# A change to a kernel

A Trainium2 kernel in Tile for eight cores. Each change is traced through the code before it is run; then its result is given, and at the end why.

## The inputs

From the reference program:

~~~python
kernel_name = 'mk_metaformer_d1_conv_nhwc512_r4_fe1062'
_drawn_inputs = setup_float32
def setup_float32(seed: int=0):
    np.random.seed(seed)
    _w = jnp.asarray
    def _rec_inputs():
        import jax
        import jax.numpy as jnp
        _gk = jax.random.key(0)
        x = -0.000125 + 0.9999 * jax.random.normal(jax.random.fold_in(_gk, 1), (16, 16, 16, 128), jnp.float32)
        return x
    x = _rec_inputs()
    def _L0_conv_setup():
        import jax, jax.numpy as jnp
        import numpy as np
        B, H, W, C = (16, 16, 16, 128)
        DIM, VDIM = (64, 64)
        key = jax.random.key(0)
        ks = jax.random.split(key, 5)
        s = 0.02
        return {'x': jax.random.normal(ks[0], (B, H, W, C), jnp.float32), 'Wq': jax.random.normal(ks[1], (C, DIM), jnp.float32) * s, 'bq': jnp.zeros((DIM,), jnp.float32), 'Wk': jax.random.normal(ks[2], (C, VDIM), jnp.float32) * s, 'bk': jnp.zeros((VDIM,), jnp.float32), 'Wv': jax.random.normal(ks[3], (C, VDIM), jnp.float32) * s, 'bv': jnp.zeros((VDIM,), jnp.float32), 'Wr': jax.random.normal(ks[4], (DIM, C), jnp.float32) * s, 'br': jnp.zeros((C,), jnp.float32)}
    _L0_conv_all = _L0_conv_setup()
    _L0_conv_in = {k: v for k, v in _L0_conv_all.items() if k in ('Wq', 'bq', 'Wk', 'bk', 'Wv', 'bv', 'Wr', 'br')}
    del _L0_conv_all
    def _L0_ffn_setup():
        import jax, jax.numpy as jnp
        import numpy as np
        NUM_EXPERTS = 8
        TOP_K = 2
        key = jax.random.key(0)
        ks = jax.random.split(key, 6)
        B, S, D, F, E = (2, 512, 128, 384, NUM_EXPERTS)
        scale = 0.02
        return {'x': jax.random.normal(ks[0], (B, S, D), dtype=jnp.float32), 'Wg': jax.random.normal(ks[1], (D, E), dtype=jnp.float32) * scale, 'W1': jax.random.normal(ks[2], (E, D, F), dtype=jnp.float32) * scale, 'W2': jax.random.normal(ks[3], (E, F, D), dtype=jnp.float32) * scale, 'W3': jax.random.normal(ks[4], (E, D, F), dtype=jnp.float32) * scale, 'b3': jax.random.normal(ks[5], (E, F), dtype=jnp.float32) * scale}
    _L0_ffn_all = _L0_ffn_setup()
    _L0_ffn_in = {k: v for k, v in _L0_ffn_all.items() if k in ('Wg', 'W1', 'W2', 'W3', 'b3')}
    del _L0_ffn_all
    return {'x': x, 'L0_conv_Wq': _L0_conv_in['Wq'], 'L0_conv_bq': _L0_conv_in['bq'], 'L0_conv_Wk': _L0_conv_in['Wk'], 'L0_conv_bk': _L0_conv_in['bk'], 'L0_conv_Wv': _L0_conv_in['Wv'], 'L0_conv_bv': _L0_conv_in['bv'], 'L0_conv_Wr': _L0_conv_in['Wr'], 'L0_conv_br': _L0_conv_in['br'], 'L0_ffn_Wg': _L0_ffn_in['Wg'], 'L0_ffn_W1': _L0_ffn_in['W1'], 'L0_ffn_W2': _L0_ffn_in['W2'], 'L0_ffn_W3': _L0_ffn_in['W3'], 'L0_ffn_b3': _L0_ffn_in['b3']}
def setup_float32(seed=0):
    import zlib
    import numpy as np
    out = dict(_drawn_inputs(seed))
    spreads = {'L0_conv_bq': (0.0, 0.8),
     'L0_conv_bk': (0.0, 0.8),
     'L0_conv_bv': (0.0, 0.8),
     'L0_conv_br': (0.0, 0.1)}
    factors = {'L0_conv_Wq': 8.0,
     'L0_conv_Wk': 8.0,
     'L0_conv_Wv': 8.0,
     'L0_conv_Wr': 8.0,
     'L0_ffn_Wg': 8.0,
     'L0_ffn_W1': 7.884,
     'L0_ffn_W2': 7.832,
     'L0_ffn_W3': 7.863,
     'L0_ffn_b3': 8.0}
    for name, (base, spread) in spreads.items():
        noise = np.random.default_rng([zlib.crc32(name.encode()), seed]).standard_normal(out[name].shape)
        drawn = base * np.exp(spread * noise) if base else spread * noise
        out[name] = jnp.asarray(drawn.astype(out[name].dtype))
    for name, factor in factors.items():
        out[name] = (out[name] * factor).astype(out[name].dtype)
    return out
def setup_inputs():
    return {k: jnp.asarray(v).astype(jnp.bfloat16) for k, v in setup_float32(0).items()}
~~~

## The kernel

This version passes the check below.

~~~python
import concourse.bass as bass
import concourse.tile as tile
from concourse import mybir
from concourse.masks import make_identity
BF = mybir.dt.bfloat16
F32 = mybir.dt.float32
ALU = mybir.AluOpType
ACTF = mybir.ActivationFunctionType
AX = mybir.AxisListType
NB = 2
TOK = 256
C = 128
DIM = 64
E = 8
F = 384
NF = 3
GC = 144
SENTINEL = 3.0e38
def input_shard_spec():
    return {"x": (("core_a", "core_b", "hbm"), None, None, None)}
def kernel(tc, ins, outs):
    nc = tc.nc
    out = outs[0]
    with (
        tc.sbuf_pool(name="const", bufs=1) as cp,
        tc.sbuf_pool(name="work", bufs=2) as wp,
        tc.sbuf_pool(name="moe", bufs=8) as mp,
        tc.psum_pool(name="acc", bufs=1) as accp,
        tc.psum_pool(name="hg", bufs=2) as hgp,
        tc.psum_pool(name="scr", bufs=1) as scp,
    ):
        x_sb = [cp.tile([128, 2, C], BF, name=f"x{b}") for b in range(NB)]
        wvk = cp.tile([128, 128], BF, name="wvk")
        wq = cp.tile([128, 128], BF, name="wq")
        rw = cp.tile([128, GC], BF, name="rw")
        wg = cp.tile([128, E], BF, name="wg")
        bq = cp.tile([128, 1], BF, name="bq")
        br = cp.tile([128, 1], BF, name="br")
        w1 = cp.tile([128, E, F], BF, name="w1")
        w3n = cp.tile([E, F], BF, name="w3n")
        w3p = cp.tile([128, E, F], BF, name="w3p")
        w2 = cp.tile([128, E, NF, C], BF, name="w2")
        def load_x(b):
            nc.sync.dma_start(
                out=x_sb[b][:],
                in_=ins["x"][b].rearrange("h w c -> (h w) c").rearrange("(p j) c -> p j c" if b == 0 else "(j p) c -> p j c", j=2),
            )
        def load_w(dst, src, e0):
            nc.sync.dma_start(out=dst[:, e0:e0 + 4], in_=src[e0:e0 + 4].rearrange("e d f -> d e f"))
        def load_w2(e0):
            nc.sync.dma_start(out=w2[:, e0:e0 + 4, :, :],
                              in_=ins["L0_ffn_W2"][e0:e0 + 4].rearrange("e (p j) d -> p e j d", j=NF))
        load_x(0)
        nc.sync.dma_start(out=wq[:, 0:DIM], in_=ins["L0_conv_Wq"][:, :])
        load_x(1)
        nc.sync.dma_start(out=rw[0:DIM, 0:128], in_=ins["L0_conv_Wr"][:, :])
        nc.sync.dma_start(out=wg[:], in_=ins["L0_ffn_Wg"][:, :])
        nc.sync.dma_start(out=wvk[:, 0:64], in_=ins["L0_conv_Wk"][:, :])
        nc.sync.dma_start(out=wvk[:, 64:128], in_=ins["L0_conv_Wv"][:, :])
        nc.sync.dma_start(out=br[:], in_=ins["L0_conv_br"][:].rearrange("(p o) -> p o", o=1))
        load_w(w3p, ins["L0_ffn_W3"], 0)
        def load_rest():
            load_w(w1, ins["L0_ffn_W1"], 4)
            load_w2(0)
            load_w2(4)
        def pair(shape, dt, name):
            return [cp.tile(shape, dt, name=f"{name}_{b}") for b in range(NB)]
        warm = cp.tile([1, 8], F32, name="warm")
        ident = cp.tile([128, 128], BF, name="ident")
        zero = cp.tile([128, 256], BF, name="zero")
        nhalf = cp.tile([128, 2], F32, name="nhalf")
        iw = cp.tile([128, 136], BF, name="iw")
        cent = cp.tile([128, 128], BF, name="cent")
        idh = cp.tile([128, 128], BF, name="idh")
        wglo = cp.tile([128, E], BF, name="wglo")
        wrT = cp.tile([128, 128], BF, name="wrT")
        wqT = cp.tile([128, 128], BF, name="wqT")
        wqr = cp.tile([128, GC], BF, name="wqr")
        acc = [accp.tile([128, 2, 136], F32, name=f"acc{b}") for b in range(NB)]
        st = pair([128, 2, 9], F32, "st")
        mv = pair([128, 2, 2], F32, "mv")
        rs = pair([128, 2], F32, "rs")
        xn = pair([128, 2, C], BF, "xn")
        xnT = pair([128, TOK], BF, "xnT")
        xT = pair([128, TOK], BF, "xT")
        nm = pair([128, 1], F32, "nm")
        ex = pair([128, TOK], BF, "ex")
        sm = pair([128, 1], F32, "sm")
        rv = pair([128, 1], F32, "rv")
        kx = pair([128, 3, 64], BF, "kx")
        xq = pair([128, 2, GC], BF, "xq")
        vm = pair([128, TOK], BF, "vm")
        m_sb = pair([128, GC], BF, "m_sb")
        st2 = pair([128, 2, 9], F32, "st2")
        mv2 = pair([128, 2, 2], F32, "mv2")
        rs2 = pair([128, 2], F32, "rs2")
        xt = pair([128, 2, C], BF, "xt")
        xtT = pair([128, 2, 128], BF, "xtT")
        xt1 = pair([128, 2, 128], BF, "xt1")
        lg = pair([128, 2, 8], F32, "lg")
        m8 = pair([128, 2, 8], F32, "m8")
        half = pair([128, 2], F32, "half")
        rep = pair([128, 2, 8], F32, "rep")
        nb = pair([128, 2], F32, "nb")
        nmr = pair([128, 2], F32, "nmr")
        th = pair([128, 2, 8], F32, "th")
        mask = pair([128, 2, 8], F32, "mask")
        cw = pair([128, 136], BF, "cw")
        cT = pair([8, 2, 128], BF, "cT")
        cb = pair([128, E, 2, 128], BF, "cb")
        xC = pair([128, E, 2, 128], BF, "xC")
        g_last = cp.tile([128, 4, 128], BF, name="g_last")
        P = {}
        small = [nc.vector, nc.gpsimd]
        def scr(b, shape, dt, name):
            return scp.tile(shape, dt, name=name, tag=f"scr{b}")
        def rstd(r, var):
            nc.gpsimd.tensor_tensor(r, var, nhalf[:, 0:r.shape[1]], op=ALU.pow)
        def set_eps(s, eps):
            nc.vector.memset(s[:, :, 6:8], 0.0)
            nc.vector.memset(s[:, :, 8:9], 128.0 * eps)
        def stats(b):
            for j in range(2):
                nc.vector.bn_stats(out=st[b][:, j, 0:6], in_=x_sb[b][:, j, :])
            for j in range(2):
                nc.vector.bn_aggr(out=mv[b][:, j, :], in_=st[b][:, j, :])
        def x_norm(b, j):
            nc.vector.tensor_scalar(
                xn[b][:, j, :], x_sb[b][:, j, :], mv[b][:, j, 0:1], rs[b][:, j:j + 1], op0=ALU.subtract, op1=ALU.mult)
        def x_transpose(b):
            pt = P["pt2", b] = hgp.tile([128, 2, 128], BF, name="pt2", tag="ph")
            for j in range(2):
                nc.tensor.transpose(pt[:, j, :], x_sb[b][:, j, :], ident[:])
        def xT_copy(b):
            nc.scalar.copy(xT[b][:], P["pt2", b][:].rearrange("p j t -> p (j t)"))
        def xn_transpose(b):
            pt = P["pt", b] = scr(b, [128, 2, 128], BF, "pt")
            for j in range(2):
                nc.tensor.transpose(pt[:, j, :], xn[b][:, j, :], ident[:])
        def xnT_copy(b):
            nc.vector.tensor_copy(xnT[b][:], P["pt", b][:].rearrange("p j t -> p (j t)"))
        def kv(b):
            pk = P["pk", b] = scr(b, [128, 512], F32, "pk")
            nc.tensor.matmul(pk[:, 0:TOK], lhsT=wvk[:], rhs=xnT[b][:], start=True, stop=True)
        def kv_max(b):
            nc.vector.tensor_reduce(nm[b][:], P["pk", b][:, 0:TOK], axis=AX.X, op=ALU.max, negate=True)
        def kv_exp(b):
            nc.scalar.activation(out=ex[b][:], in_=P["pk", b][:, 0:TOK], func=ACTF.Exp, bias=nm[b][:], scale=1.0, accum_out=sm[b][:])
        def k_transpose(b):
            pt = P["pt3", b] = scr(b, [128, 2, 128], BF, "pt3")
            for j in range(2):
                nc.tensor.transpose(pt[:, j, :], ex[b][:, j * 128:(j + 1) * 128], ident[:])
        def kx_copy(b):
            nc.vector.tensor_copy(kx[b][:, 0:2, :], P["pt3", b][:, :, 0:64])
        def kv_recip(b):
            nc.vector.reciprocal(rv[b][:], sm[b][:])
        def v_norm(b):
            small[b].tensor_scalar(vm[b][0:64, :], ex[b][64:128, :], rv[b][64:128, :], None, op0=ALU.mult)
        def q_mm(b):
            pq = P["pq", b]
            for j in range(2):
                nc.tensor.matmul(pq[:, j, :], lhsT=xnT[b][:, j * 128:(j + 1) * 128], rhs=wqr[:], start=False, stop=True, skip_group_check=True)
        def q_bias(b):
            pq = P["pq", b] = hgp.tile([128, 2, GC], F32, name="pq", tag="ph")
            nc.tensor.matmul(pq[:], lhsT=bq[:].to_broadcast([128, 128]), rhs=rw[:].unsqueeze(1).to_broadcast([128, 2, GC]),
                             start=True, stop=False, skip_group_check=True)
        def m_mm(b):
            P["pm", b] = scr(b, [128, 512], F32, "pm") if b == 0 else hgp.tile([128, 512], F32, name="pm", tag="ph")
            pm = P["pm", b]
            for j in range(2):
                nc.tensor.matmul(pm[:, 0:GC], lhsT=kx[b][:, j:j + 2, :].rearrange("p j k -> p (j k)"), rhs=xq[b][:, j, :], start=(j == 0), stop=(j == 1))
        def m_scale(b):
            if b == 0:
                nc.vector.tensor_scalar_mul(m_sb[b][:], P["pm", b][:, 0:GC], rv[b][:])
            else:
                nc.scalar.mul(m_sb[b][:], P["pm", b][:, 0:GC], rv[b][:])
        def acc_base(b):
            brb = br[:].to_broadcast([128, 128])
            kw = dict(stop=False, skip_group_check=True)
            nc.tensor.matmul(acc[b][:], lhsT=brb, rhs=iw[:].unsqueeze(1).to_broadcast([128, 2, 136]), start=True, **kw)
            nc.tensor.matmul(acc[b][:, :, 128:136], lhsT=brb, rhs=wglo[:].unsqueeze(1).to_broadcast([128, 2, 8]), start=False, **kw)
            for j in range(2):
                xTj = xT[b][:, j * 128:(j + 1) * 128]
                nc.tensor.matmul(acc[b][:, j, :], lhsT=xTj, rhs=iw[:], start=False, **kw)
                nc.tensor.matmul(acc[b][:, j, 128:136], lhsT=xTj, rhs=wglo[:], start=False, **kw)
        def acc_attn(b):
            for j in range(2):
                vj = vm[b][:, j * 128:(j + 1) * 128]
                nc.tensor.matmul(acc[b][:, j, :], lhsT=vj, rhs=m_sb[b][:, 0:136], start=False, stop=False, skip_group_check=True)
                nc.tensor.matmul(acc[b][:, j, 128:136], lhsT=vj, rhs=m_sb[b][:, 136:144], start=False, stop=True, skip_group_check=True)
        def prep_wg():
            ps = P["g0"] = hgp.tile([128, 512], F32, name="g0", tag="pg")
            nc.tensor.matmul(ps[:, 0:8], lhsT=cent[:], rhs=wg[:], start=True, stop=True)
        def prep_wg_copy():
            nc.vector.tensor_copy(iw[:, 128:136], P["g0"][:, 0:8])
            nc.vector.tensor_sub(wglo[:], P["g0"][:, 0:8], iw[:, 128:136])
        def prep_t():
            ps = hgp.tile([128, 512], BF, name="g2", tag="ph")
            nc.tensor.transpose(ps[:, 0:128], wq[:], ident[:])
            nc.scalar.copy(wqT[:], ps[:, 0:128])
        def prep_rt():
            ps = hgp.tile([128, 512], BF, name="g1", tag="ph")
            nc.tensor.transpose(ps[:, 0:128], rw[:, 0:128], ident[:])
            nc.scalar.copy(wrT[:], ps[:, 0:128])
        def prep_rg():
            ps = hgp.tile([128, 512], F32, name="g3", tag="pg")
            nc.tensor.matmul(ps[:, 0:8], lhsT=wrT[:], rhs=iw[:, 128:136], start=True, stop=False)
            nc.tensor.matmul(ps[:, 0:8], lhsT=wrT[:], rhs=wglo[:], start=False, stop=True)
            P["rg"] = ps
        def prep_rg_copy():
            ps = P["rg"]
            nc.vector.tensor_copy(rw[:, 128:136], ps[:, 0:8])
            nc.vector.tensor_sub(rw[:, 136:144], ps[:, 0:8], rw[:, 128:136])
        def prep_qr():
            ps = P["qr"] = hgp.tile([128, 512], F32, name="g4", tag="ph")
            nc.tensor.matmul(ps[:, 0:GC], lhsT=wqT[:], rhs=rw[:], start=True, stop=True)
        def prep_qr_copy():
            nc.scalar.copy(wqr[:], P["qr"][:, 0:GC])
        w3neg = tc.dram_tile([E * F], BF, name="w3neg")
        def w3_neg():
            nc.scalar.mul(w3n[:], w3n[:], -1.0)
            nc.sync.dma_start(out=w3neg[:].rearrange("(p f) -> p f", p=E), in_=w3n[:])
            load_w(w3p, ins["L0_ffn_W3"], 4)
            load_w(w1, ins["L0_ffn_W1"], 0)
        def w3_fold(e0):
            n = 4 * F
            nc.gpsimd.dma_start(out=w3p[0:127, e0:e0 + 4, :].rearrange("p e f -> p (e f)"),
                                in_=w3neg[e0 * F:e0 * F + n].rearrange("(o f) -> o f", o=1).to_broadcast([127, n]),
                                accum_op=ALU.add)
        def w3_bias():
            nc.sync.dma_start(out=w3p[127:128, :, :], in_=ins["L0_ffn_b3"].rearrange("e f -> (e f)").rearrange("(o e f) -> o e f", o=1, e=E))
        def pe_keep_busy(n, w=256):
            for _ in range(n):
                nc.tensor.matmul(acc[1][:].rearrange("p j c -> p (j c)")[:, 0:w], lhsT=zero[:, 0:128], rhs=zero[:, 0:w], start=True, stop=True)
        def ln_stats(b):
            for j in range(2):
                nc.vector.bn_stats(out=st2[b][:, j, 0:6], in_=acc[b][:, j, 0:128])
        def ln_aggr(b):
            for j in range(2):
                nc.vector.bn_aggr(out=mv2[b][:, j, :], in_=st2[b][:, j, :])
            for j in ((slice(0, 1), slice(1, 2)) if b == 0 else (slice(0, 2),)):
                rstd(rs2[b][:, j], mv2[b][:, j, 1])
        def gate_lg(b):
            (nc.vector.tensor_copy if b == 0 else nc.scalar.copy)(lg[b][:], acc[b][:, :, 128:136])
        def gate_top(b, part):
            if part == 0:
                for j in range(2):
                    nc.vector.max(out=m8[b][:, j, :], in_=lg[b][:, j, :])
            else:
                nc.vector.tensor_add(half[b][:], m8[b][:, :, 0], m8[b][:, :, 1])
                nc.vector.memset(m8[b][:, :, 2:8], SENTINEL)
        def gate_match(b, js=(0, 1)):
            for j in js:
                nc.vector.match_replace(out=rep[b][:, j, :], in_to_replace=m8[b][:, j, :], in_values=lg[b][:, j, :],
                                        imm_value=-SENTINEL)
        def gate_mask(b, j=slice(0, 2)):
            nc.vector.tensor_tensor(mask[b][:, j], rep[b][:, j], lg[b][:, j], op=ALU.not_equal)
        def gate_bias(b, j=slice(0, 2)):
            nc.vector.scalar_tensor_tensor(nb[b][:, j], in0=half[b][:, j], scalar=-0.5, in1=rs2[b][:, j], op0=ALU.mult, op1=ALU.mult)
        def ln_apply(b, j):
            nc.vector.tensor_scalar(xt[b][:, j, :], acc[b][:, j, 0:128], mv2[b][:, j, 0:1], rs2[b][:, j:j + 1],
                                    op0=ALU.subtract, op1=ALU.mult)
        def ln_bias(b):
            nc.vector.scalar_tensor_tensor(nmr[b][:], in0=mv2[b][:, :, 0], scalar=-1.0, in1=rs2[b][:], op0=ALU.mult, op1=ALU.mult)
        def ln_apply_act(b, j):
            nc.scalar.activation(out=xt[b][:, j, :], in_=acc[b][:, j, 0:128], func=ACTF.Identity,
                                 scale=rs2[b][:, j:j + 1], bias=nmr[b][:, j:j + 1])
        def xt_transpose_1():
            pt = P["pt4", 1] = scr(0, [128, 2, 128], BF, "pt4")
            for j in range(2):
                nc.tensor.transpose(pt[:, j, :], xt[1][:, j, :], ident[:])
        def xtT_copy_1():
            nc.vector.tensor_copy(xtT[1][:], P["pt4", 1][:])
            nc.gpsimd.tensor_copy(xt1[1][0:127], xtT[1][0:127])
        def gate_tanh(b, js=(0, 1)):
            for j in js:
                nc.scalar.activation(out=th[b][:, j, :], in_=lg[b][:, j, :], func=ACTF.Tanh,
                                     scale=rs2[b][:, j:j + 1], bias=nb[b][:, j:j + 1])
        def xt_transpose(b, j):
            pt = P["pt4", b, j] = hgp.tile([128, 128], BF, name="pt4", tag="pg")
            nc.tensor.transpose(pt[:], xt[b][:, j, :], ident[:])
        def xtT_copy(b, j):
            nc.vector.tensor_copy(xtT[b][:, j, :], P["pt4", b, j][:])
        def xt1_copy(b, j):
            if j == 0:
                nc.vector.tensor_copy(xt1[b][0:127, j, :], P["pt4", b, j][0:127, :])
            else:
                nc.gpsimd.tensor_copy(xt1[b][0:127, j, :], xtT[b][0:127, j, :])
        def gate_cw(b, j=slice(0, 2)):
            nc.vector.scalar_tensor_tensor(cw[b][:, 0:16].rearrange("p (j e) -> p j e", j=2)[:, j, :], in0=th[b][:, j, :], scalar=1.0,
                                           in1=mask[b][:, j, :], op0=ALU.add, op1=ALU.mult)
        def gate_cwT(b, js=(0, 1)):
            pt = P["pt5", b] = scr(b, [128, 2, 128], BF, "pt5")
            for j in js:
                nc.tensor.transpose(pt[:, j, :], cw[b][:, 8 * j:8 * j + 128], ident[:])
        def gate_cT(b, j=slice(0, 2)):
            nc.scalar.mul(cT[b][:, j, :], P["pt5", b][0:8, j, :], 0.5)
        def bcast_pe(b, j, e0, n, t):
            pb = P["pb", b, j, e0] = scr(t, [128, n, 128], F32, "pb")
            for i in range(n):
                nc.tensor.matmul(pb[:, i, :], lhsT=cw[b][:, 8 * j + e0 + i:8 * j + e0 + i + 1].to_broadcast([128, 128]), rhs=idh[:], start=True, stop=True)
        def xc_dve(b, j, e0, i0, n):
            nc.vector.tensor_mul(xC[b][:, e0 + i0:e0 + i0 + n, j, :], P["pb", b, j, e0][:, i0:i0 + n, :],
                                 xt1[b][:, j:j + 1, :].to_broadcast([128, n, 128]))
        def cb_act(b, j, e0, i0, n):
            nc.scalar.copy(cb[b][:, e0 + i0:e0 + i0 + n, j, :], P["pb", b, j, e0][:, i0:i0 + n, :])
        def xc_pool(b, js, e0, n):
            for e in range(e0, e0 + n):
                nc.gpsimd.tensor_mul(xC[b][:, e, js, :], xt1[b][:, js, :], cb[b][:, e, js, :])
        def bcast_dma(b, j0, e0, e1=E):
            for e in range(e0, e1):
                nc.sync.dma_start(out=cb[b][:, e, j0:, :], in_=cT[b][e:e + 1, j0:, :].unsqueeze(1).to_broadcast([1, 128, 2 - j0, 128]))
        NU = E * NF // 4
        NT = 4 * NU
        acts = {}
        def unit(k):
            t, u = divmod(k, NU)
            return t // 2, t % 2, [divmod(4 * u + i, NF) for i in range(4)], u == NU - 1
        def moe_h(k, act=True):
            if k >= NT:
                return
            b, j, ef, _ = unit(k)
            ph = P["h", k] = hgp.tile([128, 4, 128], F32, name="ph", tag="ph")
            for i, (e, f) in enumerate(ef):
                nc.tensor.matmul(ph[:, i, :], lhsT=w1[:, e, f::NF], rhs=xtT[b][:, j, :], start=True, stop=True)
            if act:
                moe_s(k)
        def moe_s(k):
            s = P["s", k] = mp.tile([128, 4, 128], BF, name="s")
            nc.scalar.activation(out=s[:], in_=P["h", k][:], func=ACTF.Silu)
        def moe_g(k, act=True):
            if k >= NT:
                return
            b, j, ef, _ = unit(k)
            pg = P["g", k] = hgp.tile([128, 4, 128], F32, name="pg", tag="pg") if k < NT - 1 else scr(0, [128, 4, 128], F32, "pg")
            for i, (e, f) in enumerate(ef):
                nc.tensor.matmul(pg[:, i, :], lhsT=w3p[:, e, f::NF], rhs=xC[b][:, e, j, :], start=True, stop=True)
            if act:
                moe_act(k)
        def moe_act(k):
            act = P["act", k] = mp.tile([128, 4, 128], BF, name="act")
            if k < NT - 1:
                nc.vector.tensor_mul(act[:], P["g", k][:], P["s", k][:])
            else:
                for i in (0, 2):
                    nc.scalar.copy(g_last[:, i:i + 2, :], P["g", k][:, i:i + 2, :])
                for i in (0, 2):
                    nc.vector.tensor_mul(act[:, i:i + 2, :], g_last[:, i:i + 2, :], P["s", k][:, i:i + 2, :])
        def moe_o(k):
            if k < 0:
                return
            b, j, ef, last = unit(k)
            act = P["act", k]
            for i, (e, f) in enumerate(ef):
                nc.tensor.matmul(acc[b][:, j, 0:128], lhsT=act[:, i, :], rhs=w2[:, e, f, :],
                                 start=False, stop=(last and i == 3), skip_group_check=True)
        ET = mybir.EngineType
        tok = out.rearrange("b h w c -> (b h w) c").rearrange("(r t) c -> t r c", r=8)
        LO = [0, TOK, TOK + 128, TOK + 192]
        HI = LO[1:] + [2 * TOK]
        dests = [tok[0:TOK].rearrange("(p j) r c -> p r j c", j=2)]
        dests += [tok[LO[i]:HI[i]].rearrange("(q t) r c -> q r t c", t=2) for i in range(1, 4)]
        every = [cp.tile([(HI[i] - LO[i]) // 2, 8, 2, C], BF, name=f"every{i}") for i in range(4)]
        ys = [cp.tile([128, w], BF, name=f"y{i}") for i, w in enumerate((2 * C, C, C))]
        srcs = [ys[0][:], ys[1][:], ys[2][0:64, :], ys[2][64:128, :]]
        with tc.collective(replica_groups=[list(range(8))], shared_outs=[t[:] for t in every], sems=4) as cc:
            def send(i):
                cc.remote_dma_broadcast_einops(every[i][:], srcs[i], remote_sem=cc.sems[i],
                                                repeat="R p (j c) -> S p R j c" if i == 0 else "R (q t) c -> S q R t c",
                                                sizes={"j": 2} if i == 0 else {"t": 2})
            def store(i):
                cc.wait_inc(cc.sems[i], 16, acquire=[every[i][:]])
                (nc.scalar if i == 3 else nc.sync).dma_start(out=dests[i], in_=every[i][:])
            with tc.manual_schedule(engines={ET.PE, ET.Activation, ET.DVE, ET.Pool, ET.SP}):
                nc.vector.memset(warm[:], 0.0)
                nc.scalar.activation(out=warm[:], in_=warm[:], func=ACTF.Exp)
                nc.vector.memset(zero[:], 0.0)
                nc.vector.memset(nhalf[:], -0.5)
                for b in range(NB):
                    set_eps(st[b], 1e-6)
                    set_eps(st2[b], 1e-5)
                nc.vector.memset(wq[:, DIM:128], 0.0)
                nc.vector.memset(rw[DIM:128, 0:128], 0.0)
                nc.vector.memset(bq[DIM:128, :], 0.0)
                for b in range(NB):
                    nc.vector.memset(kx[b][:, 2, :], 0.0)
                    nc.vector.memset(vm[b][DIM:128, :], 0.0)
                    nc.vector.memset(cw[b][:, 16:136], 0.0)
                    nc.vector.memset(xt1[b][:], 1.0)
                make_identity(nc, ident[:])
                nc.gpsimd.dma_start(out=w3n[:], in_=ins["L0_ffn_W3"][:, 127, :])
                nc.gpsimd.dma_start(out=bq[0:DIM, :], in_=ins["L0_conv_bq"][:].rearrange("(p o) -> p o", o=1))
                pe_keep_busy(8)
                stats(0)
                rstd(rs[0][:], mv[0][:, :, 1])
                x_transpose(0)
                xT_copy(0)
                nc.vector.tensor_copy(iw[:, 0:128], ident[:])
                nc.vector.tensor_scalar_mul(idh[:], ident[:], 0.5)
                nc.vector.tensor_scalar_add(cent[:], ident[:], -1.0 / 128.0)
                prep_t()
                pe_keep_busy(3)
                stats(1)
                x_transpose(1)
                prep_rt()
                w3_neg()
                xT_copy(1)
                prep_wg()
                pe_keep_busy(1)
                pe_keep_busy(1, 128)
                x_norm(0, 0)
                x_norm(0, 1)
                rstd(rs[1][:], mv[1][:, :, 1])
                w3_fold(0)
                w3_fold(4)
                w3_bias()
                load_rest()
                prep_wg_copy()
                xn_transpose(0)
                pe_keep_busy(1, 64)
                xnT_copy(0)
                prep_rg()
                prep_rg_copy()
                kv(0)
                pe_keep_busy(1, 128)
                prep_qr()
                pe_keep_busy(2)
                prep_qr_copy()
                q_bias(0)
                kv_max(0)
                kv_exp(0)
                x_norm(1, 0)
                q_mm(0)
                nc.scalar.copy(xq[0][:], P["pq", 0][:])
                x_norm(1, 1)
                xn_transpose(1)
                k_transpose(0)
                acc_base(0)
                nc.scalar.copy(xnT[1][:], P["pt", 1][:].rearrange("p j t -> p (j t)"))
                kx_copy(0)
                kv_recip(0)
                m_mm(0)
                kv(1)
                q_bias(1)
                q_mm(1)
                nc.scalar.copy(xq[1][:], P["pq", 1][:])
                v_norm(0)
                m_scale(0)
                kv_max(1)
                kv_exp(1)
                acc_attn(0)
                pe_keep_busy(4)
                k_transpose(1)
                nc.scalar.activation(out=warm[:], in_=ex[1][0:1, 0:8], func=ACTF.Silu)
                ln_stats(0)
                ln_aggr(0)
                pe_keep_busy(4)
                gate_lg(0)
                gate_top(0, 0)
                nc.vector.tensor_copy(kx[1][:, 0:2, :], P["pt3", 1][:, :, 0:64])
                m_mm(1)
                pe_keep_busy(1)
                acc_base(1)
                gate_top(0, 1)
                kv_recip(1)
                v_norm(1)
                gate_match(0, (0,))
                gate_bias(0, slice(0, 1))
                gate_tanh(0, (0,))
                m_scale(1)
                ln_apply(0, 0)
                gate_match(0, (1,))
                gate_mask(0, slice(0, 1))
                ln_apply(0, 1)
                gate_bias(0, slice(1, 2))
                gate_tanh(0, (1,))
                gate_cw(0, slice(0, 1))
                gate_mask(0, slice(1, 2))
                xt_transpose(0, 0)
                xt_transpose(0, 1)
                xtT_copy(0, 0)
                xt1_copy(0, 0)
                xtT_copy(0, 1)
                gate_cw(0, slice(1, 2))
                bcast_pe(0, 0, 0, 2, 0)
                xc_dve(0, 0, 0, 0, 2)
                moe_h(0)
                bcast_pe(0, 0, 2, 2, 1)
                xc_dve(0, 0, 2, 0, 2)
                xt1_copy(0, 1)
                moe_h(1)
                moe_g(0)
                gate_cwT(0, (1,))
                gate_cT(0, 1)
                bcast_dma(0, 1, 0)
                bcast_pe(0, 0, 4, 4, 1)
                cb_act(0, 0, 4, 0, 2)
                xc_pool(0, 0, 4, 2)
                moe_g(1)
                moe_h(2)
                acc_attn(1)
                moe_h(3)
                cb_act(0, 0, 4, 2, 2)
                xc_pool(0, 0, 6, 2)
                nc.vector.bn_stats(out=st2[1][:, 0, 0:6], in_=acc[1][:, 0, 0:128])
                for k in range(NT):
                    if k < NT - 4:
                        moe_g(k + 2)
                    if k == 6:
                        gate_cwT(1)
                        gate_cT(1)
                        bcast_dma(1, 0, 2)
                        bcast_dma(1, 1, 0, 2)
                    if k == 3 * NU - 1:
                        moe_o(k)
                        nc.scalar.copy(ys[1][:], acc[1][:, 0, 0:128])
                        send(1)
                        moe_h(k + 4)
                        continue
                    moe_h(k + 4)
                    if k == NT - 5:
                        moe_g(k + 3)
                        moe_g(k + 4)
                    moe_o(k)
                    if k == 0:
                        nc.vector.bn_stats(out=st2[1][:, 1, 0:6], in_=acc[1][:, 1, 0:128])
                        ln_aggr(1)
                        gate_lg(1)
                        xc_pool(0, 1, 0, E)
                    elif k == 1:
                        gate_top(1, 0)
                    elif k == 2:
                        gate_top(1, 1)
                        gate_bias(1)
                        gate_match(1)
                        gate_tanh(1, (0,))
                    elif k == 3:
                        gate_mask(1)
                        ln_bias(1)
                        gate_tanh(1, (1,))
                    elif k == 4:
                        gate_cw(1)
                        ln_apply_act(1, 0)
                    elif k == 5:
                        ln_apply(1, 1)
                    elif k == 6:
                        xt_transpose_1()
                        xtT_copy_1()
                        xc_pool(1, 0, 2, 2)
                        xc_pool(1, slice(0, 2), 4, E - 4)
                        xc_pool(1, 1, 0, 4)
                    elif k == 7:
                        bcast_pe(1, 0, 0, 2, 1)
                    elif k == 8:
                        xc_dve(1, 0, 0, 0, 2)
                    if k == 2 * NU - 1:
                        nc.scalar.copy(ys[0][:].rearrange("p (j c) -> p j c", j=2), acc[0][:, :, 0:128])
                        send(0)
                    elif k == NT - 1:
                        nc.vector.tensor_copy(ys[2][:], acc[1][:, 1, 0:128])
                        send(2)
                        send(3)
            for i in range(4):
                store(i)
~~~

## The check

Each version is built for the chip and then run in the instruction-level simulator with its race detector on. The run must end, and the outputs must be finite and agree with the reference within bounds. A version can fail by a data race, a semaphore race, a deadlock, NaN or inf, wrong values, a read of memory that it has not written, or a refusal by the build. The simulator fills memory that was never written with NaN and refuses most reads of bytes that still belong to an earlier tile. Tile gives a tile its slot at its first write; tiles of one tag take their slots in the order in which the code first writes them, while other ready work may be reordered; a deadlock over slots is found when the kernel is built.

## Change 1, to the kernel above

~~~diff
--- before.py
+++ after.py
@@ -37,7 +37,7 @@
         bq = cp.tile([128, 1], BF, name="bq")
         br = cp.tile([128, 1], BF, name="br")
         w1 = cp.tile([128, E, F], BF, name="w1")
-        w3n = cp.tile([E, F], BF, name="w3n")
+        w3n = cp.tile([128, E * F // 128], BF, name="w3n")
         w3p = cp.tile([128, E, F], BF, name="w3p")
         w2 = cp.tile([128, E, NF, C], BF, name="w2")
         def load_x(b):
@@ -57,8 +57,8 @@
         nc.sync.dma_start(out=wg[:], in_=ins["L0_ffn_Wg"][:, :])
         nc.sync.dma_start(out=wvk[:, 0:64], in_=ins["L0_conv_Wk"][:, :])
         nc.sync.dma_start(out=wvk[:, 64:128], in_=ins["L0_conv_Wv"][:, :])
+        load_w(w3p, ins["L0_ffn_W3"], 0)
         nc.sync.dma_start(out=br[:], in_=ins["L0_conv_br"][:].rearrange("(p o) -> p o", o=1))
-        load_w(w3p, ins["L0_ffn_W3"], 0)
         def load_rest():
             load_w(w1, ins["L0_ffn_W1"], 4)
             load_w2(0)
@@ -219,7 +219,7 @@
         w3neg = tc.dram_tile([E * F], BF, name="w3neg")
         def w3_neg():
             nc.scalar.mul(w3n[:], w3n[:], -1.0)
-            nc.sync.dma_start(out=w3neg[:].rearrange("(p f) -> p f", p=E), in_=w3n[:])
+            nc.sync.dma_start(out=w3neg[:].rearrange("(p f) -> p f", p=128), in_=w3n[:])
             load_w(w3p, ins["L0_ffn_W3"], 4)
             load_w(w1, ins["L0_ffn_W1"], 0)
         def w3_fold(e0):
@@ -388,7 +388,8 @@
                     nc.vector.memset(cw[b][:, 16:136], 0.0)
                     nc.vector.memset(xt1[b][:], 1.0)
                 make_identity(nc, ident[:])
-                nc.gpsimd.dma_start(out=w3n[:], in_=ins["L0_ffn_W3"][:, 127, :])
+                nc.gpsimd.dma_start(out=w3n[:],
+                                    in_=ins["L0_ffn_W3"][:, 127, :].rearrange("e (a f) -> e a f", a=128 // E))
                 nc.gpsimd.dma_start(out=bq[0:DIM, :], in_=ins["L0_conv_bq"][:].rearrange("(p o) -> p o", o=1))
                 pe_keep_busy(8)
                 stats(0)
@@ -407,7 +408,7 @@
                 xT_copy(1)
                 prep_wg()
                 pe_keep_busy(1)
-                pe_keep_busy(1, 128)
+                pe_keep_busy(1, 160)
                 x_norm(0, 0)
                 x_norm(0, 1)
                 rstd(rs[1][:], mv[1][:, :, 1])
~~~

### Trace

1. Hunks in order.
 - (a) `w3n` goes from `[E, F]` = [8, 384] to `[128, E * F // 128]` = [128, 24], in `cp`.
 - (b) `load_w(w3p, ..., 0)` moves one place earlier on the sync queue, before the `br` load.
 - (c) The store to `w3neg` views it with `p=128` instead of `p=E`.
 - (d) The gpsimd load of `w3n` views its source as `e (a f) -> e a f` with a = 128 // 8 = 16.
 - (e) One `pe_keep_busy(1, 128)` becomes `pe_keep_busy(1, 160)`, on `acc[1]`.

2. Hunk (a), size and readers. E * F // 128 = 3072 // 128 = 24 with no remainder, so 128 × 24 = 3072 elements, as before. Bytes per partition drop from 768 to 48, so space cannot overflow. The name `w3n` occurs in three places: the load, `nc.scalar.mul(w3n[:], w3n[:], -1.0)` and the store. None still indexes the old shape.

3. Hunk (d), by hand. `ins["L0_ffn_W3"][:, 127, :]` is [8, 384], with an expert stride of 128 × 384 = 49152. The split gives [8, 16, 24] with strides 49152, 24, 1. The pair (e, a) does not merge into one stride, which is why three dims remain. Walked in order, element (e, a, f) is the (384e + 24a + f)-th. The destination [128, 24] walked in order puts that element at p = 16e + a, column f.
 - First: e=0, a=0 lands on partition 0.
 - Middle: e=3, a=5 lands on partition 53.
 - Last: e=7, a=15 lands on partition 127.
 All 128 × 24 elements are written once.

4. Does a rank-2 destination against a rank-3 source pass the builder? The shapes differ, though the counts agree at 3072. The printed code holds one `dma_start` with unequal ranks: `bcast_dma` writes `cb[b][:, e, j0:, :]`, [128, 2-j0, 128], from `[1, 128, 2 - j0, 128]`. So unequal ranks alone are not refused. That case differs only by a leading 1, though, so it does not fully settle a split of 128 into 8 × 16. The builder's check is not printed; this stays a residual doubt toward H.

5. Could the pattern step partitions in a later dim? The Trainium skill's DMA page warns that an SBUF-side pattern whose non-leading dim steps whole partitions is mis-addressed. Here the SBUF side is plain `w3n[:]`, with dim 0 the 128 partitions and dim 1 the 24 columns. The three-dim side is DRAM, where the same page tells authors to do such blocking. As written, the pattern keeps the rule. The dtype is BF16 on both sides and the queue is gpsimd, so nothing is illegal there.

6. Hunk (c): `w3neg[:].rearrange("(p f) -> p f", p=128)` is [128, 24], equal in shape to `w3n[:]`. Partition p, column f goes to 24p + f = 24(16e + a) + f = 384e + 24a + f. That is the old flat order e·F + f. `w3_fold(4)` reads `w3neg[1536:3072]`, experts 4 to 7, as before, and `w3_fold(0)` reads [0:1536]. Values stay right.

7. Ordering of load, negation, store and fold. `nc.scalar.mul` covers [128, 24], exactly the bytes the load writes. It needs that load's completion, which Tile tracks through the `w3n` tile, and the store follows the mul through the same tile. The folds read `w3neg`, a DRAM tile written whole by the store. Writer and readers keep their names and places in the program, so no wait goes missing and no unwritten byte is read.

8. Hunk (b): does anything depend on `br` arriving before the first half of `w3p`? `br` is read only in `acc_base` through `br[:].to_broadcast`, and that matmul waits on the `br` tile. `w3p[:, 0:4]` is next touched by `w3_fold(0)`, an accumulating DMA, and the skill says such a DMA must wait for the earlier write's completion. Tile sees both accesses to the `w3p` tile, with the load still first in program order. The two swapped DMAs touch different tiles.

9. Hunk (e): `acc[1]` is [128, 2, 136], flattened to 272 fp32 columns, 1088 bytes, in one 2 KiB bank. Columns 0:160 fit, and `zero[:, 0:160]` lies in a 256-wide tile memset to 0. At 160 columns the write crosses j=0 into j=1 (136 to 159), but no live sum is there. `acc_base(1)` comes later in the same PE stream and its first matmul has `start=True` over all 272 columns, clearing the bank's bits and overwriting. Earlier calls already write 256 columns, so the state left is no different.

10. Neighbours: no instruction is added or removed on any compute engine, and the manual order is unchanged apart from one wider matmul. No tag or semaphore count changes, so no new deadlock cycle or semaphore race arises.

11. Weighing: the index maps of load and store compose to the old flat layout, and nothing found is a certain fault. The riskiest new access is the [8, 16, 24] load into [128, 24]. Its element order is closed by `p=128` in the store; its acceptance by the builder rests on the unequal ranks in `bcast_dma`. The forecast is a pass, with a build refusal of that shape pair as the remaining risk.

Verdict before the run: it passes the check (chance of passing: 85 in 100).

### Result

The version passed the check.

## Why change 1 passed

A near version read memory that it had not written, or went out of bounds:

~~~text
concourse.bass_interp.WorkerFailure: Worker process crashed during simulation: 1 (exit code 1), 2 (exit code 1), 3 (exit code 1), 4 (exit code 1), 5 (exit code 1), 6 (exit code 1), 7 (exit code 1), 8 (exit code 1)
Worker 1 raised ValueError: w3n_121: access pattern [[384, 8], [1, 384]] at element offset 0, with 2-byte elements, spans bytes [0, 768) of each partition, counted from the tensor's first byte there, but the tensor's bytes there are [0, 48). On trn2 a run past the end does not wrap into the next partition: it lands on whatever is allocated after the tensor in the same one. Keep the access inside the tensor, or allocate one tensor that covers the whole range
[cut]
~~~

From that version to this one:

~~~diff
--- before.py
+++ after.py
@@ -389,5 +389,5 @@
                     nc.vector.memset(xt1[b][:], 1.0)
                 make_identity(nc, ident[:])
-                nc.gpsimd.dma_start(out=w3n[:].rearrange("(e a) f -> e a f", e=E),
+                nc.gpsimd.dma_start(out=w3n[:],
                                     in_=ins["L0_ffn_W3"][:, 127, :].rearrange("e (a f) -> e a f", a=128 // E))
                 nc.gpsimd.dma_start(out=bq[0:DIM, :], in_=ins["L0_conv_bq"][:].rearrange("(p o) -> p o", o=1))
~~~

The change could most easily break at the `w3n` load. The tile is now [128, 24], and the source is split as `"e (a f) -> e a f"` into [8, 16, 24]. The line that keeps it right is `out=w3n[:]`: the SBUF side steps partitions in dim 0 only, and the blocking sits on the DRAM side, where the Trainium skill's DMA page sends it. Element (e, a, f) lands on partition 16e + a, column f; the store with `p=128` puts it at 24(16e + a) + f = 384e + 24a + f, the flat order that `w3_fold` reads.

The near version wrote `w3n[:].rearrange("(e a) f -> e a f", e=E)`. Its dim a steps whole partitions on the SBUF side. The message shows the pattern as `[[384, 8], [1, 384]]`, spanning bytes [0, 768) of each partition where the tensor has [0, 48): 16 × 24 = 384 elements run along one partition, 2 bytes each. The rule is the same page's: the SBUF side takes its partitions from dim 0 alone, and a later step runs on inside the partition; the message states the second half, that a run past the end does not wrap into the next partition. The tile's new shape is what exposes that; this form drops the rearrange. The builder's acceptance of [128, 24] against [8, 16, 24] is shown by this pass.

The trace in hindsight. Step 5 decided it, asking whether a later dim steps partitions and closing on plain `w3n[:]`; steps 3 and 6 compose the index maps correctly. Step 4's count of one `dma_start` with unequal ranks stands, since `bcast_dma` pairs [128, 2-j0, 128] with [1, 128, 2-j0, 128], while `load_x`, `w3_fold` and the other plain loads and stores match in rank. Step 4 rests on a builder check left out; the pass settles that doubt for the build and simulator. A chip was not run.

To carry over. When an SBUF tile is reshaped to more partitions, check that every DMA on it steps partitions through dim 0 only and that the blocking is on the DRAM side or done with separate DMAs, then compose load and store index maps.
